# A change to a kernel

A Trainium2 kernel in Tile for eight cores. Each change is traced through the code before it is run; then its result is given, and at the end why.

## The inputs

From the reference program:

~~~python
kernel_name = 'mk_recurrent_d1_jaxref_r4_e9a0b2'
~~~

The reference program's inputs, by name, type and shape, before any split over the cores:

~~~text
L0_attn_x: bfloat16 [4, 1024, 256]
L0_attn_W_in: bfloat16 [8, 1024, 256]
L0_attn_conv_w: bfloat16 [8, 512, 4]
L0_attn_conv_b: bfloat16 [8, 512]
L0_attn_W_x: bfloat16 [8, 48, 512]
L0_attn_W_dt: bfloat16 [8, 512, 16]
L0_attn_b_dt: bfloat16 [8, 512]
L0_attn_A_log: bfloat16 [8, 512, 16]
L0_attn_D_par: bfloat16 [8, 512]
L0_attn_W_out: bfloat16 [8, 256, 512]
L0_ffn_Wr: bfloat16 [256, 8]
L0_ffn_W1: bfloat16 [8, 256, 1024]
L0_ffn_b1: bfloat16 [8, 1024]
L0_ffn_W2: bfloat16 [8, 1024, 256]
L0_ffn_b2: bfloat16 [8, 256]
~~~

## The kernel

This version passes the check below.

~~~python
from collections import deque
from contextlib import ExitStack
from concourse import mybir, bass
from concourse.libnrt import get_dma_mask_from_physical, logical_to_physical_core_id, PhysicalAddress
from concourse.masks import make_identity
BF = mybir.dt.bfloat16
F = mybir.dt.float32
ACT = mybir.ActivationFunctionType
OP = mybir.AluOpType
POOL = mybir.EngineType.Pool
DEPTH, T, TC, NCH = 8, 1024, 512, 2
NS = 16
FMAX = 3.4028234663852886e38
LIM = 1048576.0
XLIM = 1e24
MANUAL = {mybir.EngineType.Activation, mybir.EngineType.PE, mybir.EngineType.DVE}
def input_shard_spec():
    row = ("core_a", "core_b")
    return {
        "L0_attn_x": (row, None, None),
        "L0_attn_conv_w": (None, "hbm", None),
        "L0_attn_conv_b": (None, "hbm"),
        "L0_attn_W_dt": (None, "hbm", None),
        "L0_attn_b_dt": (None, "hbm"),
        "L0_attn_A_log": (None, "hbm", None),
        "L0_attn_D_par": (None, "hbm"),
    }
def kernel(tc, ins, outs):
    nc = tc.nc
    V, S, G, PE, SY = nc.vector, nc.scalar, nc.gpsimd, nc.tensor, nc.sync
    I = {k[3:]: v for k, v in ins.items()}
    I = {k.replace("attn_", "").replace("ffn_", ""): v for k, v in I.items()}
    out = outs[0]
    hs = SY.partition_id() % 2
    hv = V.partition_id() % 2
    with ExitStack() as st:
        cst = st.enter_context(tc.sbuf_pool(name="cst", bufs=1))
        dram = st.enter_context(tc.tile_pool(name="dr", bufs=1, space=bass.MemoryType.DRAM))
        ps = st.enter_context(tc.psum_pool(name="ps", bufs=3))
        psb = st.enter_context(tc.psum_pool(name="psb", bufs=3))
        psy = st.enter_context(tc.psum_pool(name="psy", bufs=1))
        def cl_tile(shape, dt, name):
            return ps.tile(shape, dt, name=name, tag="cl")
        idb = cst.tile([128, 128], BF, name="idb")
        make_identity(nc, idb[:])
        idf = cst.tile([128, 128], F, name="idf")
        make_identity(nc, idf[:])
        onec = cst.tile([128, 1], BF, name="onec")
        V.memset(onec[:], 1.0)
        ones = cst.tile([1, 128], BF, name="ones")
        V.memset(ones[:], 1.0)
        pown = cst.tile([1, NCH, TC], F, name="pown")
        ppar = cst.tile([1, NCH, TC], F, name="ppar")
        x32 = cst.tile([128, 2, T], F, name="x32")
        xb = cst.tile([128, 2, 3 + T], BF, name="xb")
        xto = cst.tile([128, 4, 256], BF, name="xto")
        gate = cst.tile([128, 4, 256], BF, name="gate")
        acc = cst.tile([128, 4, 256], F, name="acc")
        xob = cst.tile([128, 2, 4, 128], BF, name="xob")
        oh = cst.tile([128, 4, 8], F, name="oh")
        b1c = cst.tile([128, 8, 8], F, name="b1c")
        ur = cst.tile([128, NCH, 2, TC], BF, name="ur")
        yr = cst.tile([128, NCH, 2, TC], BF, name="yr")
        dB_d = [dram.tile([128 * 8193], BF, name=f"dB_d{i}") for i in range(2)]
        C_d = [dram.tile([16, TC], BF, name=f"C_d{i}") for i in range(2)]
        every = cst.tile([128, 8, 512], BF, name="every")
        every0 = dram.tile([8, 128, 512], BF, name="every0")
        def full(d, r):
            return d[0:128 * r].rearrange("(k r) -> k r", r=r)
        def diag(d, r):
            return d[:].rearrange("(k r) -> k r", r=r + 1)[:, 0:r].rearrange("k (n m) -> k n m", m=128)[:, :, 0]
        rt = st.enter_context(tc.sbuf_pool(name="rt", bufs=1))
        wt = st.enter_context(tc.sbuf_pool(name="wt", bufs=2))
        w1p = st.enter_context(tc.sbuf_pool(name="w1p", bufs=1))
        wt3 = st.enter_context(tc.sbuf_pool(name="wt3", bufs=3))
        cc = st.enter_context(tc.collective(replica_groups=[list(range(8))], shared_outs=[ur[:], yr[:], every[:], every0[:], ppar[:]], sems=8))
        def exchange(dst, src, sem):
            for arm in tc.SwitchCoreId([POOL], n=128):
                pd = logical_to_physical_core_id(arm.logical ^ 1, 0, trn_type="TRN2")
                mask = get_dma_mask_from_physical(arm.pa.phys, pd)
                pa = PhysicalAddress.from_phys(pd)
                cc.remote_dma(dst, src, remote_sem=sem, pid=pa.pnc, routing_id=pa.rid, dma_engine_mask=mask)
            cc.wait_inc(sem, bin(mask).count("1"), acquire=[dst])
        def prep_load(l):
            wi = w1p.tile([128, 4, 256], BF, name="wi")
            for j in range(2):
                SY.dma_start(wi[:, j, :], I["W_in"][l, bass.ds(hs * 256 + j * 128, 128), :])
                SY.dma_start(wi[:, 2 + j, :], I["W_in"][l, bass.ds(hs * 256 + 512 + j * 128, 128), :])
            cw = w1p.tile([128, 2, 4], BF, name="cw")
            SY.dma_start(cw[:], I["conv_w"][l].rearrange("(b p) r -> p b r", p=128))
            al = w1p.tile([128, 2, 16], BF, name="al")
            SY.dma_start(al[:], I["A_log"][l].rearrange("(b p) r -> p b r", p=128))
            vec = w1p.tile([128, 3, 2], BF, name="vec")
            for j, nm in enumerate(("conv_b", "b_dt", "D_par")):
                SY.dma_start(vec[:, j, :], I[nm][l].rearrange("(b p) -> p b", p=128))
            wd = w1p.tile([128, 2, 16], BF, name="wd")
            SY.dma_start(wd[:], I["W_dt"][l].rearrange("(b p) r -> p b r", p=128))
            wo = w1p.tile([128, 2, 2, 256], BF, name="wo")
            wx = w1p.tile([48, 2, 256], BF, name="wx")
            for s in range(2):
                off = hs * 256 if s == 0 else hs * (-256) + 256
                SY.dma_start(wx[:, s, :], I["W_x"][l, :, bass.ds(off, 256)])
                for db in range(2):
                    SY.dma_start(wo[:, db, s, :], I["W_out"][l, db * 128:(db + 1) * 128, bass.ds(off, 256)])
            return wi, cw, al, vec, wd, wo, wx
        def prep(l, W, loads):
            wi, cw, al, vec, wd, wo, wx = loads
            bias = wt.tile([128, 2, 2], F, name="bias")
            G.tensor_copy(bias[:], vec[:, 0:2, :])
            W["bias"] = bias
            dcw = w1p.tile([128, 8, 128], BF, name="dcw")
            for b in range(2):
                G.tensor_tensor(dcw[:, 4 * b:4 * b + 4], idb[:].unsqueeze(1).to_broadcast([128, 4, 128]), cw[:, b, :].unsqueeze(2).to_broadcast([128, 4, 128]), OP.mult)
            A = wt.tile([128, 2, NS], F, name="A")
            S.activation(A[:], al[:], ACT.Exp)
            G.tensor_scalar(A[:], A[:], -1.0, None, OP.mult)
            W["A"] = A
            dD = wt3.tile([128, 2, 128], BF, name="dD")
            G.tensor_tensor(dD[:], idb[:].unsqueeze(1).to_broadcast([128, 2, 128]), vec[:, 2, :].unsqueeze(2).to_broadcast([128, 2, 128]), OP.mult)
            W["dD"] = dD
            yield 1
            wxt = wt.tile([128, 4, 49], BF, name="wxt")
            V.memset(wxt[:, :, 48:49], 1.0)
            p = cl_tile([128, 4, 48], BF, "p_wx")
            for q in range(4):
                PE.transpose(p[:, q, :], wx[:, q // 2, (q % 2) * 128:(q % 2 + 1) * 128], idb[0:48, 0:48])
            S.activation(wxt[:, :, 0:48], p[:], ACT.Copy)
            W["wxt"] = wxt
            yield 1
            wdt = wt.tile([16, 2, 128], BF, name="wdt")
            p = cl_tile([16, 2, 128], BF, "p_wd")
            for cb in range(2):
                PE.transpose(p[:, cb, :], wd[:, cb, :], idb[:])
            S.activation(wdt[:], p[:], ACT.Copy)
            W["wdt"] = wdt
            yield 1
            wz = wt.tile([128, 2, 2, 128], BF, name="wz")
            p = cl_tile([128, 2, 2, 128], BF, "p_wz")
            for db in range(2):
                for cb in range(2):
                    PE.transpose(p[:, db, cb, :], wi[:, 2 + cb, db * 128:(db + 1) * 128], idb[:])
            S.activation(wz[:], p[:], ACT.Copy)
            W["wz"] = wz
            yield 1
            wk = wt.tile([128, 2, 2, 4, 128], BF, name="wk")
            for db in range(2):
                for cb in range(2):
                    p = cl_tile([128, 4, 128], F, "p_wk")
                    for k in range(4):
                        PE.matmul(p[:, k, :], wi[:, cb, db * 128:(db + 1) * 128], dcw[:, cb * 4 + k, :], start=True, stop=True)
                    S.activation(wk[:, db, cb], p[:], ACT.Copy)
                    yield 1
            W["wk"] = wk
            wot = wt3.tile([128, 4, 2, 128], BF, name="wot")
            p = cl_tile([128, 4, 2, 128], BF, "p_wo")
            for q in range(4):
                for db in range(2):
                    PE.transpose(p[:, q, db, :], wo[:, db, q // 2, (q % 2) * 128:(q % 2 + 1) * 128], idb[:])
                if q == 1:
                    yield 1
            S.activation(wot[:], p[:], ACT.Copy)
            W["wot"] = wot
            yield 1
        def router():
            xo32 = rt.tile([128, 2, 4, 128], F, name="xo32")
            for db in range(2):
                V.tensor_copy(xo32[:, db].rearrange("p (c b) k -> p c b k", b=2), x32[:, db, :].rearrange("p (c h k b) -> p c h b k", h=2, k=128, b=2)[:, :, bass.ds(hv, 1), :, :].squeeze(2))
            G.tensor_copy(xob[:], xo32[:])
            wr32 = rt.tile([128, 2, 8], F, name="wr32")
            V.tensor_copy(wr32[:], wr[:])
            pl = cl_tile([128, 4, 8], F, "pl")
            for c in range(4):
                for db in range(2):
                    PE.matmul(pl[:, c, :], xo32[:, db, c, :], wr32[:, db, :], start=(db == 0), stop=(db == 1))
            lg = rt.tile([128, 4, 8], F, name="lg")
            V.tensor_copy(lg[:], pl[:])
            mx = rt.tile([128, 4], F, name="mx")
            V.reduce_max(mx[:], lg[:], axis=mybir.AxisListType.X)
            mxb = mx[:].unsqueeze(2).to_broadcast([128, 4, 8])
            yield 1
            sh = rt.tile([128, 4, 8], F, name="sh")
            V.tensor_tensor(sh[:], lg[:], mxb, OP.subtract)
            S.activation(sh[:], sh[:], ACT.Exp)
            sm = rt.tile([128, 4], F, name="sm")
            V.reduce_sum(sm[:], sh[:], axis=mybir.AxisListType.X)
            pm = rt.tile([128, 4], F, name="pm")
            V.reciprocal(pm[:], sm[:])
            rank = rt.tile([128, 4, 8], F, name="rank")
            for e in range(8):
                V.memset(rank[:, :, e], float(8 - e))
            V.tensor_tensor(oh[:], lg[:], mxb, OP.is_ge)
            V.tensor_tensor(oh[:], oh[:], rank[:], OP.mult)
            V.reduce_max(mx[:], oh[:], axis=mybir.AxisListType.X)
            V.tensor_tensor(oh[:], oh[:], mxb, OP.is_equal)
            V.tensor_tensor(oh[:], oh[:], pm[:].unsqueeze(2).to_broadcast([128, 4, 8]), OP.mult)
            yield 1
            pb = cl_tile([128, 8, 8], BF, "pb")
            for fb in range(8):
                PE.transpose(pb[:, fb, :], b1r[:, fb * 128:(fb + 1) * 128], idb[0:8, 0:8])
            V.tensor_copy(b1c[:], pb[:])
            yield 1
        with ExitStack() as s1:
            p1 = s1.enter_context(tc.sbuf_pool(name="p1", bufs=1))
            xt = p1.tile([128, 8, 256], BF, name="xt")
            for q in range(2):
                SY.dma_start(xt[:, 4 * q:4 * q + 4, :], I["x"][0].rearrange("(t p) d -> p t d", p=128)[:, 4 * q:4 * q + 4, :])
            loads0 = prep_load(0)
            for c in range(NCH):
                SY.dma_start(xto[:, 2 * c:2 * c + 2, :], I["x"][0, bass.ds(hs * 256 + c * TC, 256), :].rearrange("(p b) d -> p b d", b=2))
            wr = rt.tile([128, 2, 8], BF, name="wr")
            SY.dma_start(wr[:], I["Wr"][:, :].rearrange("(b p) e -> p b e", p=128))
            b1r = rt.tile([8, 1024], BF, name="b1r")
            SY.dma_start(b1r[:], I["b1"][:, :])
            z = p1.tile([128, 4096], BF, name="zeros")
            G.memset(z[:], 0.0)
            for d in dB_d:
                for hh in range(2):
                    SY.dma_start(full(d, 8192)[:, hh * 4096:(hh + 1) * 4096], z[:])
            st6 = p1.tile([128, 8, 6], F, name="st6")
            mv = p1.tile([128, 8, 2], F, name="mv")
            for t in range(8):
                V.bn_stats(st6[:, t, :], xt[:, t, :])
                V.bn_aggr(mv[:, t, :], st6[:, t, :])
            rstd = p1.tile([128, 8], F, name="rstd")
            V.tensor_scalar(rstd[:], mv[:, :, 1], 1e-5, None, OP.add)
            S.activation(rstd[:], rstd[:], ACT.Ln)
            S.activation(rstd[:], rstd[:], ACT.Exp, scale=-0.5)
            xn = p1.tile([128, 8, 256], F, name="xn")
            for t in range(8):
                V.tensor_scalar(xn[:, t, :], xt[:, t, :], mv[:, t, 0:1], rstd[:, t:t + 1], OP.subtract, OP.mult)
            V.memset(xb[:, :, 0:3], 0.0)
            for q in range(2):
                for db in range(2):
                    pt = cl_tile([128, 512], F, "pt")
                    for j in range(4):
                        PE.transpose(pt[:, j * 128:(j + 1) * 128], xn[:, 4 * q + j, db * 128:(db + 1) * 128], idf[:])
                    S.activation(xb[:, db, 3 + q * 512:3 + (q + 1) * 512], pt[:], ACT.Copy)
                    V.tensor_copy(x32[:, db, q * 512:(q + 1) * 512], pt[:])
            Ws = {0: {}}
            for _ in prep(0, Ws[0], loads0):
                pass
        apool = st.enter_context(tc.sbuf_pool(name="apool", bufs=7))
        hpool = st.enter_context(tc.sbuf_pool(name="hpool", bufs=7))
        ctp = st.enter_context(tc.sbuf_pool(name="ctp", bufs=5))
        qp = st.enter_context(tc.sbuf_pool(name="qp", bufs=3))
        cl = st.enter_context(tc.sbuf_pool(name="cl", bufs=2))
        c1 = st.enter_context(tc.sbuf_pool(name="c1", bufs=1))
        def pre(l, c, W, R):
            i = l * NCH + c
            t0 = c * TC
            R["W"] = W
            u = cl.tile([128, 2, TC], BF, name="u")
            px = [cl_tile([128, TC], F, f"px{cb}") for cb in range(2)]
            for db in range(2):
                for cb in range(2):
                    for k in range(4):
                        PE.matmul(px[cb][:], W["wk"][:, db, cb, k, :], xb[:, db, t0 + k:t0 + k + TC], start=(k == 0 and db == 0), stop=(k == 3 and db == 1))
                    if db == 0 or cb == 0:
                        yield 1
            zs = cl.tile([128, 2, TC], BF, name="zs")
            pz = [cl_tile([128, TC], F, f"pz{cb}") for cb in range(2)]
            for cb in range(2):
                S.activation(u[:, cb], px[cb][:], ACT.Silu, bias=W["bias"][:, 0, cb:cb + 1])
            hold[0] = 1
            for cb in range(2):
                for db in range(2):
                    PE.matmul(pz[cb][:], W["wz"][:, db, cb, :], xb[:, db, 3 + t0:3 + t0 + TC], start=(db == 0), stop=(db == 1))
                if cb == 0:
                    yield 3
            for cb in range(2):
                S.activation(zs[:, cb], pz[cb][:], ACT.Silu)
            hold[0] = 0
            yield 2
            V.tensor_scalar(u[:], u[:], LIM, None, OP.min)
            exchange(ur[:, c], u[:], cc.sems[c])
            R["u"], R["zs"] = u, zs
            yield 6
            us = [u[:, 0, :], u[:, 1, :], ur[:, c, 0, :], ur[:, c, 1, :]]
            pd = cl_tile([49, TC], F, "pd")
            for q in range(4):
                PE.matmul(pd[:], W["wxt"][:, q, :], us[q], start=(q == 0), stop=(q == 3))
            xd = cl.tile([49, TC], BF, name="xd")
            R["xd"] = xd
            pbt = cl_tile([128, 4, NS], F, "pbt")
            for kb in range(4):
                for q in range(4):
                    PE.matmul(pbt[:, kb, :], us[q][:, kb * 128:(kb + 1) * 128], W["wxt"][:, q, 16:32], start=(q == 0), stop=(q == 3))
                if kb == 1:
                    yield 1
            V.tensor_scalar(xd[:], pd[:], LIM, -LIM, OP.min, OP.max)
            cd, dd = C_d[i % 2], dB_d[i % 2]
            SY.dma_start(cd[:], xd[32:48, :])
            yield 1
            bt = c1.tile([128, 4, NS], BF, name="bt")
            V.tensor_scalar(bt[:], pbt[:], LIM, -LIM, OP.min, OP.max)
            SY.dma_start(diag(dd, 8192), bt[:].rearrange("p b n -> p (b n)"))
            dl = cl.tile([128, 2, TC], BF, name="dl")
            pdt = [cl_tile([128, TC], F, f"pdt{cb}") for cb in range(2)]
            for cb in range(2):
                PE.matmul(pdt[cb][:], W["wdt"][:, cb, :], xd[0:16, :], start=True, stop=True)
            for cb in range(2):
                S.activation(dl[:, cb], pdt[cb][:], ACT.Softplus, bias=W["bias"][:, 1, cb:cb + 1])
            yield 1
            R["dB"] = []
            R["cb"] = []
            for q in range(4):
                dB = qp.tile([128, 4, 4, 128], BF, name="dB")
                if i == 0 and q == 0:
                    V.tensor_tensor(dB[:], idb[:].unsqueeze(1).unsqueeze(1).to_broadcast([128, 4, 4, 128]), bt[:, :, 0:4].unsqueeze(3).to_broadcast([128, 4, 4, 128]), OP.mult)
                else:
                    SY.dma_start(dB[:], full(dd, 8192).rearrange("p (b n m) -> p b n m", n=16, m=128)[:, :, 4 * q:4 * q + 4, :])
                R["dB"].append(dB)
                ct = qp.tile([128, 4, TC], BF, name="cbt")
                SY.dma_start(ct[:], cd[4 * q:4 * q + 4, :].unsqueeze(0).to_broadcast([128, 4, TC]))
                R["cb"].append(ct)
            yield 6
            du = c1.tile([128, 2, TC], BF, name="du")
            V.tensor_tensor(du[:], dl[:], u[:], OP.mult)
            R["dl"] = dl
            yield 1
            pT = cl_tile([128, 2, 4, 128], BF, "pT")
            for cb in range(2):
                for kb in range(4):
                    PE.transpose(pT[:, cb, kb, :], du[:, cb, kb * 128:(kb + 1) * 128], idb[:])
            duT = cl.tile([128, 2, 4, 128], BF, name="duT")
            S.activation(duT[:], pT[:], ACT.Copy)
            R["duT"] = duT
            yield 1
        def mass(l, c, R):
            xa = c1.tile([49, TC], BF, name="xa")
            S.activation(xa[:], R["xd"][:], ACT.Abs)
            yield 1
            pm_ = cl_tile([1, TC], F, "pmass")
            for cb in range(2):
                PE.matmul(pm_[:], onec[:], R["zs"][:, cb, :], start=(cb == 0), stop=False)
            PE.matmul(pm_[:], onec[0:49], xa[:], start=False, stop=True)
            yield 2
            if l == 0:
                S.activation(pown[:, c, :], pm_[:], ACT.Copy)
            else:
                ms = c1.tile([1, TC], F, name="ms")
                S.activation(ms[:], pm_[:], ACT.Copy)
                G.tensor_tensor(pown[:, c, :], pown[:, c, :], ms[:], OP.add)
            if l == DEPTH - 1:
                exchange(ppar[:, c], pown[:, c], cc.sems[6 + c])
            yield 1
        def post(l, c, R):
            W, py = R["W"], R["py"]
            xf = c1.tile([128, 2, 2, 128], F, name="xf")
            t0 = c * TC
            yg = c1.tile([128, 2, TC], BF, name="yg")
            for cb in range(2):
                V.scalar_tensor_tensor(yg[:, cb], R["zs"][:, cb], LIM, py[:, cb], OP.min, OP.mult)
            exchange(yr[:, c], yg[:], cc.sems[2 + c])
            yield 7
            ys = [yg[:, 0, :], yg[:, 1, :], yr[:, c, 0, :], yr[:, c, 1, :]]
            po = [cl_tile([128, TC], F, f"po{db}") for db in range(2)]
            for db in range(3):
                if db < 2:
                    for q in range(4):
                        PE.matmul(po[db][:], W["wot"][:, q, db, :], ys[q], start=(q == 0), stop=(q == 3))
                if db > 0 and l == DEPTH - 1:
                    own = "p (h k b) -> p h b k"
                    V.tensor_tensor(xf[:, db - 1].unsqueeze(1), po[db - 1][:].rearrange(own, h=2, b=2)[:, bass.ds(hv, 1)], x32[:, db - 1, t0:t0 + TC].rearrange(own, h=2, b=2)[:, bass.ds(hv, 1)], OP.add)
                elif db > 0:
                    V.tensor_tensor(x32[:, db - 1, t0:t0 + TC], po[db - 1][:], x32[:, db - 1, t0:t0 + TC], OP.add)
                    V.tensor_scalar(xb[:, db - 1, 3 + t0:3 + t0 + TC], x32[:, db - 1, t0:t0 + TC], XLIM, -XLIM, OP.min, OP.max)
                yield 1
            if l == DEPTH - 1:
                yield from final(c, xf)
        def moe_load(e):
            w1 = c1.tile([128, 2, 1024], BF, name="w1")
            w2 = c1.tile([128, 8, 256], BF, name="w2")
            b2 = c1.tile([1, 256], BF, name="b2")
            SY.dma_start(w1[:], I["W1"][e].rearrange("(b p) f -> p b f", p=128))
            SY.dma_start(w2[:], I["W2"][e].rearrange("(b p) f -> p b f", p=128))
            SY.dma_start(b2[:], I["b2"][e:e + 1, :])
            return w1, w2, b2
        def moe(e, loads):
            w1, w2, b2 = loads
            h = c1.tile([128, 8, 512], BF, name="h")
            for fb in range(8):
                ph = cl_tile([128, 512], F, "ph")
                for db in range(2):
                    PE.matmul(ph[:], w1[:, db, fb * 128:(fb + 1) * 128], xob[:, db].rearrange("p c k -> p (c k)"), start=(db == 0), stop=(db == 1))
                S.activation(h[:, fb, :], ph[:], ACT.Gelu, bias=b1c[:, fb, e:e + 1])
                hold[0] = 1 if fb < 7 else 0
                yield 1
            for c in range(4):
                po = cl_tile([128, 256], F, "po")
                for fb in range(8):
                    PE.matmul(po[:], h[:, fb, c * 128:(c + 1) * 128], w2[:, fb, :], start=(fb == 0), stop=False)
                    if fb == 3:
                        yield 1
                PE.matmul(po[:], ones[:], b2[:], start=False, stop=True)
                yield 1
                if e == 0:
                    V.tensor_scalar(acc[:, c, :], po[:], oh[:, c, e:e + 1], None, OP.mult)
                else:
                    V.scalar_tensor_tensor(acc[:, c, :], po[:], oh[:, c, e:e + 1], acc[:, c, :], OP.mult, OP.add)
                yield 1
            if e == 7:
                S.activation(gate[:], acc[:], ACT.Silu)
        def keep(c):
            init = 0.0 if c == 0 else pown[:, c - 1, TC - 1:TC]
            V.tensor_tensor_scan(pown[:, c, :], pown[:, c, :], ppar[:, c, :], init, OP.max, OP.max)
            ok = c1.tile([1, 2, 128], BF, name="ok")
            V.tensor_scalar(ok[:].unsqueeze(1), pown[:, c, :].rearrange("p (h k b) -> p h b k", h=2, b=2)[:, bass.ds(hv, 1), :, :], 0.99 * LIM, None, OP.is_lt)
            yield 1
            pk = cl_tile([128, 2], F, "pk")
            for b in range(2):
                PE.matmul(pk[:, b:b + 1], ok[:, b, :], onec[0:1], start=True, stop=True)
            yield 2
            kp = c1.tile([128, 2], F, name="kp")
            V.tensor_copy(kp[:], pk[:])
            for b in range(2):
                V.tensor_scalar(gate[:, 2 * c + b, :], gate[:, 2 * c + b, :], kp[:, b:b + 1], None, OP.mult)
            yield 1
        def final(c, xf):
            t0 = c * TC
            pf = cl_tile([128, 2, 256], F, "pf")
            for b in range(2):
                for db in range(2):
                    PE.transpose(pf[:, b, db * 128:(db + 1) * 128], xf[:, db, b, :], idf[:])
            yield 2
            s = c1.tile([128, 2, 256], F, name="sfin")
            o = c1.tile([128, 2, 256], BF, name="o")
            for b in range(2):
                V.scalar_tensor_tensor(s[:, b], pf[:, b], FMAX, gate[:, 2 * c + b, :], OP.min, OP.mult)
                V.scalar_tensor_tensor(o[:, b], s[:, b], -FMAX, xto[:, 2 * c + b, :], OP.max, OP.add)
            ev = every[:] if c else every0[:].rearrange("r p f -> p r f")
            inc = cc.remote_dma_broadcast_einops(ev, o[:].rearrange("p b d -> p (b d)"), remote_sem=cc.sems[4 + c], repeat="R p f -> S p R f")
            cc.wait_inc(cc.sems[4 + c], inc, acquire=[ev])
            for b in range(4):
                (SY if b % 2 == 0 else S).dma_start(out[b, t0:t0 + TC, :].rearrange("(r p b) d -> p r (b d)", r=2, b=2), ev[:, 2 * b:2 * b + 2])
            yield 1
        hold = [0]
        class Side:
            def __init__(self, *gens):
                self.q, self.wait = deque(gens), 0
            def step(self):
                if self.wait > 0:
                    self.wait -= 1
                    return False
                while self.q:
                    d = next(self.q[0], None)
                    if d is None:
                        self.q.popleft()
                        continue
                    self.wait = d - 1
                    return True
                return False
            def drain(self):
                while self.q:
                    self.wait = 0
                    self.step()
        n = DEPTH * NCH
        LA, LAG, LB, NSTEP = 12, 6, 1, 32
        Rs = {0: {}}
        order = [(q, cb, j) for q in range(4) for cb in range(2) for j in range(4)]
        def emit_exp(i, s):
            R = Rs[i]
            q, cb, j = order[s]
            if j % 2 == 0:
                R.setdefault("a", {})[s // 2] = apool.tile([128, 2, TC], F, name="a")
            S.activation(R["a"][s // 2][:, j % 2, :], R["dl"][:, cb, :], ACT.Exp, scale=R["W"]["A"][:, cb, 4 * q + j:4 * q + j + 1])
        def emit_b(i, s):
            R = Rs[i]
            q, cb, j = order[s]
            bp = psb.tile([128, TC], F, name="bp")
            for kb in range(4):
                PE.matmul(bp[:, kb * 128:(kb + 1) * 128], R["duT"][:, cb, kb, :], R["dB"][q][:, kb, j, :], start=True, stop=True)
            R.setdefault("bs", {})[s] = bp
        def emit_y(i, s):
            R = Rs[i]
            q, cb, j = order[s]
            if s == 0:
                R["py"] = psy.tile([128, 2, TC], F, name="py")
            py = R["py"]
            if q == 0 and j == 0:
                PE.matmul(py[:, cb, :], R["W"]["dD"][:, cb, :], R["u"][:, cb, :], start=True, stop=False)
            PE.matmul(py[:, cb, :], idb[:], R["ct"].pop(s), start=False, stop=(q == 3 and j == 3))
        with tc.manual_schedule(engines=MANUAL):
            Side(pre(0, 0, Ws[0], Rs[0])).drain()
            exp_at, y_q = [0, 0], deque()
            hc = ml = None
            ploads = prep_load(1)
            b_at = [0, 0]
            moe_at = {2 * e + 1: e for e in range(7)} | {14: 7}
            def advance_exp(i, s, most):
                while most > 0:
                    ei, es = exp_at
                    if ei >= n or ei * NSTEP + es > i * NSTEP + s + LA or ei not in Rs or "dl" not in Rs[ei]:
                        return
                    emit_exp(ei, es)
                    es += 1
                    exp_at[:] = [ei, es] if es < NSTEP else [ei + 1, 0]
                    most -= 1
            def advance_b(i, s):
                while b_at[0] * NSTEP + b_at[1] <= i * NSTEP + s + LB:
                    bi, bs = b_at
                    if bi >= n or bi not in Rs or "duT" not in Rs[bi]:
                        return
                    emit_b(bi, bs)
                    bs += 1
                    b_at[:] = [bi, bs] if bs < NSTEP else [bi + 1, 0]
            for i in range(n):
                l, c = divmod(i, NCH)
                chain, fill = [], []
                fill.append(mass(l, c, Rs[i]))
                if i > 0:
                    def late(i=i):
                        yield 2 * LAG
                        while any(a == i - 1 for a, _ in y_q):
                            yield 1
                        yield from post(*divmod(i - 1, NCH), Rs[i - 1])
                    chain.append(late())
                if i == 0:
                    fill.append(router())
                if c == 0 and l + 1 < DEPTH:
                    Ws[l + 1] = {}
                    fill.insert(0, prep(l + 1, Ws[l + 1], ploads))
                elif c == 1 and l + 2 < DEPTH:
                    ploads = prep_load(l + 2)
                if i + 1 in moe_at:
                    ml = moe_load(moe_at[i + 1])
                if i in moe_at:
                    fill.insert(0, moe(moe_at[i], mloads))
                mloads = ml
                if i + 1 < n:
                    ln, cn = divmod(i + 1, NCH)
                    Rs[i + 1] = {}
                    chain.append(pre(ln, cn, Ws[ln], Rs[i + 1]))
                if i == n - 1:
                    fill += [keep(0), keep(1)]
                chain, fill = Side(*chain), Side(*fill)
                if i == 0:
                    chain.wait = fill.wait = 12
                    advance_exp(0, 0, LA)
                new = cl.tile([128, 2, NS], F, name="hc")
                for s in range(NSTEP):
                    q, cb, j = order[s]
                    if not hold[0]:
                        advance_exp(i, s, 3 if s == 0 and i == 0 else 2)
                    while exp_at[0] < i or exp_at[0] == i and exp_at[1] <= s:
                        advance_exp(i, s, 1)
                    if s == NSTEP - 1:
                        chain.drain()
                        fill.drain()
                    R = Rs[i]
                    advance_b(i, s)
                    busy = s < NSTEP - 1 and chain.step()
                    if j % 2 == 0:
                        H = hpool.tile([128, 2, TC], BF, name="H")
                    init = 0.0 if c == 0 else hc[:, cb, 4 * q + j:4 * q + j + 1]
                    V.tensor_tensor_scan(H[:, j % 2, :], R["a"][s // 2][:, j % 2, :], R["bs"].pop(s)[:], init, OP.mult, OP.add)
                    if j % 2 == 1:
                        R["a"].pop(s // 2)
                        if c < NCH - 1:
                            G.tensor_copy(new[:, cb, 4 * q + j - 1:4 * q + j + 1], H[:, :, TC - 1])
                        ct = ctp.tile([128, 2, TC], BF, name="ct")
                        (V if i == n - 1 and s >= NSTEP - 3 else G).tensor_tensor(ct[:], H[:], R["cb"][q][:, j - 1:j + 1, :], OP.mult)
                        R.setdefault("ct", {})
                        for k in range(2):
                            R["ct"][s - 1 + k] = ct[:, k, :]
                            y_q.append((i, s - 1 + k))
                    most = 2
                    while y_q and most > 0:
                        yi, ys_ = y_q[0]
                        if i * NSTEP + s - (yi * NSTEP + ys_) < LAG or (ys_ < 4 and yi == i and s < LAG + 3):
                            break
                        y_q.popleft()
                        emit_y(yi, ys_)
                        most -= 1
                    if s < NSTEP - 1:
                        busy = chain.step() or busy
                        if not busy or s % 3 == 0:
                            fill.step()
                hc = new
            while y_q:
                emit_y(*y_q.popleft())
            Side(post(DEPTH - 1, 1, Rs[n - 1])).drain()
~~~

## The check

Each version is built for the chip and then run in the instruction-level simulator with its race detector on. The run must end, and the outputs must be finite and agree with the reference within bounds. A version can fail by a data race, a semaphore race, a deadlock, NaN or inf, wrong values, a read of memory that it has not written, or a refusal by the build. The simulator fills memory that was never written with NaN and refuses most reads of bytes that still belong to an earlier tile. Tile gives a tile its slot at its first write; tiles of one tag take their slots in the order in which the code first writes them, while other ready work may be reordered; a deadlock over slots is found when the kernel is built. The race detector takes semaphore waits and drains, with what follows from them, as order. Queue order serves between TensorE's matmuls and transposes, except in the row-tile case below; on another engine it does not order a compute instruction's write after an earlier compute instruction's read, whatever the distance. It also counts as data races, when nothing orders them, two engines on one PSUM bank and 32-partition quadrant, reads included; two matmuls from different row tiles of one tiling mode into one bank and quadrant; and two Pool instructions in which different Q7 cores both read or both write the same 16 partitions, the cores being counted from each operand's start partition. A wait on an engine's compute instruction covers its earlier compute instructions. Most reads of SBUF or PSUM bytes last written under another tensor's name are refused, padding included.

## Change 1, to the kernel above

~~~diff
--- before.py
+++ after.py
@@ -13,6 +13,7 @@
 FMAX = 3.4028234663852886e38
 LIM = 1048576.0
 XLIM = 1e24
+BIG, AMIN = 1e30, 1e-27
 MANUAL = {mybir.EngineType.Activation, mybir.EngineType.PE, mybir.EngineType.DVE}
 def input_shard_spec():
     row = ("core_a", "core_b")
@@ -37,7 +38,7 @@
         cst = st.enter_context(tc.sbuf_pool(name="cst", bufs=1))
         dram = st.enter_context(tc.tile_pool(name="dr", bufs=1, space=bass.MemoryType.DRAM))
         ps = st.enter_context(tc.psum_pool(name="ps", bufs=3))
-        psb = st.enter_context(tc.psum_pool(name="psb", bufs=3))
+        psb = st.enter_context(tc.psum_pool(name="psb", bufs=2))
         psy = st.enter_context(tc.psum_pool(name="psy", bufs=1))
         def cl_tile(shape, dt, name):
             return ps.tile(shape, dt, name=name, tag="cl")
@@ -54,8 +55,8 @@
         x32 = cst.tile([128, 2, T], F, name="x32")
         xb = cst.tile([128, 2, 3 + T], BF, name="xb")
         xto = cst.tile([128, 4, 256], BF, name="xto")
-        gate = cst.tile([128, 4, 256], BF, name="gate")
-        acc = cst.tile([128, 4, 256], F, name="acc")
+        acc = cst.tile([128, 4, 256], BF, name="acc")
+        gate = acc
         xob = cst.tile([128, 2, 4, 128], BF, name="xob")
         oh = cst.tile([128, 4, 8], F, name="oh")
         b1c = cst.tile([128, 8, 8], F, name="b1c")
@@ -113,7 +114,7 @@
                 G.tensor_tensor(dcw[:, 4 * b:4 * b + 4], idb[:].unsqueeze(1).to_broadcast([128, 4, 128]), cw[:, b, :].unsqueeze(2).to_broadcast([128, 4, 128]), OP.mult)
             A = wt.tile([128, 2, NS], F, name="A")
             S.activation(A[:], al[:], ACT.Exp)
-            G.tensor_scalar(A[:], A[:], -1.0, None, OP.mult)
+            G.tensor_scalar(A[:], A[:], -1.0, -AMIN, OP.mult, OP.min)
             W["A"] = A
             dD = wt3.tile([128, 2, 128], BF, name="dD")
             G.tensor_tensor(dD[:], idb[:].unsqueeze(1).to_broadcast([128, 2, 128]), vec[:, 2, :].unsqueeze(2).to_broadcast([128, 2, 128]), OP.mult)
@@ -240,9 +241,9 @@
             for _ in prep(0, Ws[0], loads0):
                 pass
         apool = st.enter_context(tc.sbuf_pool(name="apool", bufs=7))
-        hpool = st.enter_context(tc.sbuf_pool(name="hpool", bufs=7))
-        ctp = st.enter_context(tc.sbuf_pool(name="ctp", bufs=5))
-        qp = st.enter_context(tc.sbuf_pool(name="qp", bufs=3))
+        hpool = st.enter_context(tc.sbuf_pool(name="hpool", bufs=4))
+        ctp = st.enter_context(tc.sbuf_pool(name="ctp", bufs=6))
+        qp = st.enter_context(tc.sbuf_pool(name="qp", bufs=4))
         cl = st.enter_context(tc.sbuf_pool(name="cl", bufs=2))
         c1 = st.enter_context(tc.sbuf_pool(name="c1", bufs=1))
         def pre(l, c, W, R):
@@ -305,8 +306,8 @@
             R["cb"] = []
             for q in range(4):
                 dB = qp.tile([128, 4, 4, 128], BF, name="dB")
-                if i == 0 and q == 0:
-                    V.tensor_tensor(dB[:], idb[:].unsqueeze(1).unsqueeze(1).to_broadcast([128, 4, 4, 128]), bt[:, :, 0:4].unsqueeze(3).to_broadcast([128, 4, 4, 128]), OP.mult)
+                if i == 0 and q < 2:
+                    (V if q == 0 else G).tensor_tensor(dB[:], idb[:].unsqueeze(1).unsqueeze(1).to_broadcast([128, 4, 4, 128]), bt[:, :, 4 * q:4 * q + 4].unsqueeze(3).to_broadcast([128, 4, 4, 128]), OP.mult)
                 else:
                     SY.dma_start(dB[:], full(dd, 8192).rearrange("p (b n m) -> p b n m", n=16, m=128)[:, :, 4 * q:4 * q + 4, :])
                 R["dB"].append(dB)
@@ -316,6 +317,13 @@
             yield 6
             du = c1.tile([128, 2, TC], BF, name="du")
             V.tensor_tensor(du[:], dl[:], u[:], OP.mult)
+            if c > 0:
+                a0 = cl.tile([128, 2, NS], F, name="a0")
+                V.tensor_tensor(a0[:], W["A"][:], dl[:, :, 0:1].to_broadcast([128, 2, NS]), OP.mult)
+                S.activation(a0[:], a0[:], ACT.Exp)
+                R["a0"] = a0
+                R["inj"] = cl.tile([128, 2, NS], BF, name="inj")
+            V.memset(dl[:, :, 0:1], BIG)
             R["dl"] = dl
             yield 1
             pT = cl_tile([128, 2, 4, 128], BF, "pT")
@@ -345,12 +353,11 @@
                 exchange(ppar[:, c], pown[:, c], cc.sems[6 + c])
             yield 1
         def post(l, c, R):
-            W, py = R["W"], R["py"]
+            W = R["W"]
             xf = c1.tile([128, 2, 2, 128], F, name="xf")
             t0 = c * TC
-            yg = c1.tile([128, 2, TC], BF, name="yg")
-            for cb in range(2):
-                V.scalar_tensor_tensor(yg[:, cb], R["zs"][:, cb], LIM, py[:, cb], OP.min, OP.mult)
+            emit_yg(l * NCH + c, 1)
+            yg = R["yg"]
             exchange(yr[:, c], yg[:], cc.sems[2 + c])
             yield 7
             ys = [yg[:, 0, :], yg[:, 1, :], yr[:, c, 0, :], yr[:, c, 1, :]]
@@ -455,34 +462,45 @@
                     self.wait = 0
                     self.step()
         n = DEPTH * NCH
-        LA, LAG, LB, NSTEP = 12, 6, 1, 32
+        LA, LAG, LB, NSTEP, NPAIR = 12, 6, 1, 32, 16
         Rs = {0: {}}
-        order = [(q, cb, j) for q in range(4) for cb in range(2) for j in range(4)]
+        order = [(q, cb, j) for cb in range(2) for q in range(4) for j in range(4)]
         def emit_exp(i, s):
             R = Rs[i]
             q, cb, j = order[s]
             if j % 2 == 0:
                 R.setdefault("a", {})[s // 2] = apool.tile([128, 2, TC], F, name="a")
             S.activation(R["a"][s // 2][:, j % 2, :], R["dl"][:, cb, :], ACT.Exp, scale=R["W"]["A"][:, cb, 4 * q + j:4 * q + j + 1])
-        def emit_b(i, s):
+        def emit_b(i, p):
             R = Rs[i]
-            q, cb, j = order[s]
-            bp = psb.tile([128, TC], F, name="bp")
-            for kb in range(4):
-                PE.matmul(bp[:, kb * 128:(kb + 1) * 128], R["duT"][:, cb, kb, :], R["dB"][q][:, kb, j, :], start=True, stop=True)
-            R.setdefault("bs", {})[s] = bp
+            bp = psb.tile([128, 2, TC], F, name="bp")
+            for k in range(2):
+                q, cb, j = order[2 * p + k]
+                for kb in range(4):
+                    carry = kb == 0 and i % NCH > 0
+                    PE.matmul(bp[:, k, kb * 128:(kb + 1) * 128], R["duT"][:, cb, kb, :], R["dB"][q][:, kb, j, :], start=True, stop=not carry)
+                    if carry:
+                        PE.matmul(bp[:, k, 0:1], idb[:], R["inj"][:, cb, 4 * q + j:4 * q + j + 1], start=False, stop=True)
+            R.setdefault("bs", {})[p] = bp
+        def emit_inj(i, cb, hc):
+            R = Rs[i]
+            V.tensor_tensor(R["inj"][:, cb], R["a0"][:, cb], hc[:, cb], OP.mult)
         def emit_y(i, s):
             R = Rs[i]
             q, cb, j = order[s]
-            if s == 0:
-                R["py"] = psy.tile([128, 2, TC], F, name="py")
-            py = R["py"]
             if q == 0 and j == 0:
-                PE.matmul(py[:, cb, :], R["W"]["dD"][:, cb, :], R["u"][:, cb, :], start=True, stop=False)
-            PE.matmul(py[:, cb, :], idb[:], R["ct"].pop(s), start=False, stop=(q == 3 and j == 3))
+                R["py"] = psy.tile([128, TC], F, name="py")
+                PE.matmul(R["py"][:], R["W"]["dD"][:, cb, :], R["u"][:, cb, :], start=True, stop=False)
+            PE.matmul(R["py"][:], idb[:], R["ct"].pop(s), start=False, stop=(q == 3 and j == 3))
+        def emit_yg(i, cb):
+            R = Rs[i]
+            if cb == 0:
+                R["yg"] = cl.tile([128, 2, TC], BF, name="yg")
+            V.scalar_tensor_tensor(R["yg"][:, cb], R["zs"][:, cb], LIM, R["py"][:], OP.min, OP.mult)
+            gated.add((i, cb))
         with tc.manual_schedule(engines=MANUAL):
             Side(pre(0, 0, Ws[0], Rs[0])).drain()
-            exp_at, y_q = [0, 0], deque()
+            exp_at, y_q, gated, late_yg = [0, 0], deque(), set(), []
             hc = ml = None
             ploads = prep_load(1)
             b_at = [0, 0]
@@ -496,14 +514,14 @@
                     es += 1
                     exp_at[:] = [ei, es] if es < NSTEP else [ei + 1, 0]
                     most -= 1
-            def advance_b(i, s):
-                while b_at[0] * NSTEP + b_at[1] <= i * NSTEP + s + LB:
+            def advance_b(i, p):
+                while b_at[0] * NPAIR + b_at[1] <= i * NPAIR + p + LB:
                     bi, bs = b_at
                     if bi >= n or bi not in Rs or "duT" not in Rs[bi]:
                         return
                     emit_b(bi, bs)
                     bs += 1
-                    b_at[:] = [bi, bs] if bs < NSTEP else [bi + 1, 0]
+                    b_at[:] = [bi, bs] if bs < NPAIR else [bi + 1, 0]
             for i in range(n):
                 l, c = divmod(i, NCH)
                 chain, fill = [], []
@@ -542,37 +560,46 @@
                     q, cb, j = order[s]
                     if not hold[0]:
                         advance_exp(i, s, 3 if s == 0 and i == 0 else 2)
-                    while exp_at[0] < i or exp_at[0] == i and exp_at[1] <= s:
-                        advance_exp(i, s, 1)
-                    if s == NSTEP - 1:
-                        chain.drain()
-                        fill.drain()
                     R = Rs[i]
-                    advance_b(i, s)
-                    busy = s < NSTEP - 1 and chain.step()
-                    if j % 2 == 0:
+                    p = s // 2
+                    if s % 2 == 0:
+                        while exp_at[0] < i or exp_at[0] == i and exp_at[1] <= s + 1:
+                            advance_exp(i, s, 1)
+                        if s == 2 and c > 0:
+                            emit_inj(i, 1, hc)
+                        if s == NSTEP - 2:
+                            chain.drain()
+                            fill.drain()
+                            if c + 1 < NCH:
+                                emit_inj(i + 1, 0, new)
+                        advance_b(i, p)
+                        busy = s < NSTEP - 2 and chain.step()
                         H = hpool.tile([128, 2, TC], BF, name="H")
-                    init = 0.0 if c == 0 else hc[:, cb, 4 * q + j:4 * q + j + 1]
-                    V.tensor_tensor_scan(H[:, j % 2, :], R["a"][s // 2][:, j % 2, :], R["bs"].pop(s)[:], init, OP.mult, OP.add)
-                    if j % 2 == 1:
-                        R["a"].pop(s // 2)
+                        flat = "p k t -> p (k t)"
+                        V.tensor_tensor_scan(H[:].rearrange(flat), R["a"].pop(p)[:].rearrange(flat), R["bs"].pop(p)[:].rearrange(flat), 0.0, OP.mult, OP.add)
                         if c < NCH - 1:
-                            G.tensor_copy(new[:, cb, 4 * q + j - 1:4 * q + j + 1], H[:, :, TC - 1])
+                            G.tensor_copy(new[:, cb, 4 * q + j:4 * q + j + 2], H[:, :, TC - 1])
                         ct = ctp.tile([128, 2, TC], BF, name="ct")
-                        (V if i == n - 1 and s >= NSTEP - 3 else G).tensor_tensor(ct[:], H[:], R["cb"][q][:, j - 1:j + 1, :], OP.mult)
-                        R.setdefault("ct", {})
+                        (V if i == n - 1 and s >= NSTEP - 4 else G).tensor_tensor(ct[:], H[:], R["cb"][q][:, j:j + 2, :], OP.mult)
                         for k in range(2):
-                            R["ct"][s - 1 + k] = ct[:, k, :]
-                            y_q.append((i, s - 1 + k))
-                    most = 2
-                    while y_q and most > 0:
-                        yi, ys_ = y_q[0]
-                        if i * NSTEP + s - (yi * NSTEP + ys_) < LAG or (ys_ < 4 and yi == i and s < LAG + 3):
-                            break
-                        y_q.popleft()
-                        emit_y(yi, ys_)
-                        most -= 1
-                    if s < NSTEP - 1:
+                            R.setdefault("ct", {})[s + k] = ct[:, k, :]
+                            y_q.append((i, s + k))
+                        while late_yg:
+                            emit_yg(*late_yg.pop())
+                        most = 4
+                        while y_q and most > 0:
+                            yi, ys_ = y_q[0]
+                            before = (yi, 0) if ys_ == 16 else (yi - 1, 1)
+                            if i * NSTEP + s - (yi * NSTEP + ys_) < LAG - 1 or ys_ % 16 == 0 and before[0] >= 0 and before not in gated:
+                                break
+                            y_q.popleft()
+                            emit_y(yi, ys_)
+                            if ys_ == 15:
+                                late_yg.append((yi, 0))
+                            most -= 1
+                    else:
+                        busy = s < NSTEP - 2 and chain.step()
+                    if s < NSTEP - 2:
                         busy = chain.step() or busy
                         if not busy or s % 3 == 0:
                             fill.step()
~~~

### Trace

1. Diff, hunk by hunk.
 - Constants `BIG, AMIN = 1e30, 1e-27`.
 - `psb` goes 3→2 bufs; `bp` becomes [128,2,512] F (two banks); `py` becomes [128,512] F (one bank).
 - `gate = acc`, with `acc` now bf16.
 - `A` is clamped to at most -1e-27.
 - Pools: `hpool` 7→4, `ctp` 5→6, `qp` 3→4.
 - At i=0, `dB` for q=1 is built on Pool.
 - New tiles `a0` and `inj` in `cl`; column 0 of `dl` is set to BIG.
 - `yg` moves from `c1` to `cl`, written by `emit_yg`.
 - `order` has cb outermost; `emit_b` works by pair and adds a carry matmul; new `emit_inj` and `gated`.
 - The step loop scans pairs on even s and drains the side queues at s=30.

2. PSUM space. `ps` has 3 one-bank slots, `psb` 2×2 banks, `psy` 1 bank: 3+4+1=8, the whole memory. Each `bp` matmul writes 128 columns or 1 column within one bank. The scan reads 1024 fp32 over two banks; the Trainium skill (advanced details) says one instruction may read several PSUM banks. It fits.

3. SBUF bytes per partition, small tiles padded to 32.
 - `cst`: 44480 with `gate` gone and `acc` at 2048. `rt`: 6720. `wt`: 2×6208=12416. `w1p`: 7360. `wt3`: 3×2560=7680.
 - `apool`: 7×4096=28672. `hpool`: 8192. `ctp`: 12288. `qp`: 4×8192=32768.
 - `cl`: 2×(u, zs, dl, duT, yg 2048 each, xd 1024, hc 128, a0 128, inj 64)=23168.
 - `c1`: 27808, without `yg`.
 - Sum: 211552. The SBUF page gives about 208 KiB usable. About 1.4 KB is left, and `p1` is closed before `apool` opens. It fits, narrowly.

4. Does the flattened scan separate the two rows? The second row starts at element 512 with state H[511] of the first. `V.memset(dl[:, :, 0:1], BIG)` makes the exp argument A·1e30 ≤ -1e-27·1e30 = -1000, so a=0 there. The clamp covers the smallest A; the ScalarE page gives exp(-inf)=0 for a huge one. The state is finite (u and B are capped at LIM, a≤1), so 0·H+b=b. bf16 holds 1e30. Separated.

5. Is the true `dl[0]` lost? `du` and `a0` read `dl` on V before the memset, and `R["dl"] = dl` comes after it, so no exp is written before it. The write-after-read on V is an ordinary tile dependency, which Tile tracks with its semaphores. Closed.

6. The carry. For c=1 column 0 must be a0·h+b0. `emit_b` writes columns 0–127 with start, then `bp[:, k, 0:1]` with start=False. The first matmul left the column's bit set, so the second adds. kb=1 then starts and clears the bank's bits, not its data, after the addition. k=1 is another bank. The group's stop is on a matmul that writes column 0 alone; the PSUM page says `last_mm` has no observable effect. `idb` and `inj` are both bf16, K=128. Values right; the extra bf16 rounding of a0·h is one rounding on an already-bf16 `hc`.

7. Is `inj` written before it is read?
 - cb=0: at i even, s=30, after `chain.drain()` has created `a0`, `emit_inj(i + 1, 0, new)` runs; `new[:,0]` was filled at s=0..14 because cb is now outermost. Next, `advance_b(i, 15)` reaches 16(i+1)+0 and emits pair 0 of i+1. Written first.
 - cb=1: `emit_inj(i, 1, hc)` at s=2; pair 8 is emitted at p=7, s=14. `hc[:,1]` was finished at the previous s=30.

8. `bp` slots. At p the code emits pair p+1, taking the slot of p-1, whose scan is already written. Two slots suffice. `apool`: at s the exps reach s+12, pair p+6; p..p+6 is seven tiles, and p-1 is already scanned. No cycle. The forced exp loop needs es≤s+1, within s+LA, with `dl` present after the previous drain; it ends.

9. y order and `py`.
 - At even s, ys ≤ s-5 is allowed. y14 and y15 go at s=20, and `late_yg` gets (i,0). At s=22 `emit_yg(i,0)` is written before the y loop, so y16 and y17 pass the gate. At s=30, y24 and y25 go; at the next i, s=0, 2, 4 take 26..31.
 - `late` yields 12 with two chain steps per s, so step 13 falls at s=6, where `post` runs `emit_yg(i-1,1)` before the y loop. y0 of the new i is eligible exactly there and its gate is set.
 - i=0: `before[0]` is -1, so the gate is skipped. End: 26..31 of i=15 are flushed, then `post` writes cb=1.
 - Each new `py` follows the read of the former in code, so one bank does not deadlock.

10. `ctp` and `hpool`. Outstanding ct pairs are at most p-3..p, four of six. H has only its carry copy and its ct as readers, both written in the same step. Four slots suffice.

11. `qp` with cb outermost: all four q tiles live through cb=1. `pre(i+1)` reaches its dB loads at chain step 40, s=19, when pair 10 is emitted. Loads for q=1..3 must wait for pairs 11, 13, 15. Could this lock? Between s=19 and s=30 the manual engines issue `du`, `a0` and the `pT` transposes, none reading the new dB. `dB(i+1,0)` needs only pair 9, and its first reader is the pair written at s=30 after pair 15. SY is not in MANUAL. C_d and dB_d alternate by i%2. No cycle.

12. i=0, q=1 on Pool: `bt` and `idb` are SBUF tiles, all 128 partitions from start 0; broadcast shapes [128,4,4,128] match the V form and the (b n m) layout. Legal.

13. `yg` in `cl`: two slots; cb=0 at s=22, cb=1 at s=6 of the next i, then `exchange`. Sends still follow both halves, so overwriting the peer's `yr[:, c]` still follows its last read through the peer's next `u`. The semaphore counts are unchanged.

14. `gate = acc`: `S.activation(gate, acc, Silu)` becomes in place, elementwise. Only one expert has a nonzero weight, so bf16 loses one rounding. In i=15, `keep(0)` multiplies `gate` at s=7 and `final(0)` reads it at step 25, s=12. Order kept.

15. `cl`-tagged PSUM tiles: chain and fill steps interleave as before for s<30; the drain at s=30 comes after the chain has ended at step 47 (s=23). Three live tiles remain the most.

16. Weighing: no fault followed to a failure. The riskiest new access is the carry matmul reading `inj` ahead of the next chunk, closed by `emit_inj(i + 1, 0, new)` standing before `advance_b`. Residual risks are the 1.4 KB SBUF margin and the partial stop. The forecast is a pass.

Verdict before the run: it passes the check (chance of passing: 77 in 100).

### Result

The version produced NaN or inf.

~~~text
concourse.bass_interp.WorkerFailure: Worker process crashed during simulation: 1 (exit code 1), 2 (exit code 1), 3 (exit code 1), 4 (exit code 1), 7 (exit code 1), 8 (exit code 1)
Worker 1 raised bass_rust.NonfiniteError: dt.bfloat16@dl_535_set:[[1024, 128], [1, 512]]_scaled_and_biased has 128 nonfinite elements, 0.1953125%
(The other workers' errors are in this exception's `raised`, and on stderr.)
~~~

## Trying a fix

Worker 1's message names the scaled input of an activation that reads `dl`. Its pattern `[[1024, 128], [1, 512]]` is one `cb` row, 65536 elements, of which 128 (0.1953125%) are nonfinite, one per partition: likely column 0. `V.memset(dl[:, :, 0:1], BIG)` sets that column to 1e30, and `emit_exp` multiplies it by `A`. The clamp `-AMIN` bounds `A` only near zero, so any magnitude above about 3.4e8 overflows fp32 to -inf. Step 4 allowed exp(-inf), but the check refuses the argument. No fixed `BIG` suits every `A`. A repair can give the flattened scan a zero factor at each row start without an overflowing product. Writing 0.0 into `a` after its exponentials does so whatever `A` is, and leaves `dl` true.

~~~diff
--- before.py
+++ after.py
@@ -14,5 +14,4 @@
 LIM = 1048576.0
 XLIM = 1e24
-BIG, AMIN = 1e30, 1e-27
 MANUAL = {mybir.EngineType.Activation, mybir.EngineType.PE, mybir.EngineType.DVE}
 def input_shard_spec():
@@ -115,5 +114,5 @@
             A = wt.tile([128, 2, NS], F, name="A")
             S.activation(A[:], al[:], ACT.Exp)
-            G.tensor_scalar(A[:], A[:], -1.0, -AMIN, OP.mult, OP.min)
+            G.tensor_scalar(A[:], A[:], -1.0, None, OP.mult)
             W["A"] = A
             dD = wt3.tile([128, 2, 128], BF, name="dD")
@@ -324,5 +323,4 @@
                 R["a0"] = a0
                 R["inj"] = cl.tile([128, 2, NS], BF, name="inj")
-            V.memset(dl[:, :, 0:1], BIG)
             R["dl"] = dl
             yield 1
@@ -577,5 +575,7 @@
                         H = hpool.tile([128, 2, TC], BF, name="H")
                         flat = "p k t -> p (k t)"
-                        V.tensor_tensor_scan(H[:].rearrange(flat), R["a"].pop(p)[:].rearrange(flat), R["bs"].pop(p)[:].rearrange(flat), 0.0, OP.mult, OP.add)
+                        a = R["a"].pop(p)
+                        V.memset(a[:, :, 0:1], 0.0)
+                        V.tensor_tensor_scan(H[:].rearrange(flat), a[:].rearrange(flat), R["bs"].pop(p)[:].rearrange(flat), 0.0, OP.mult, OP.add)
                         if c < NCH - 1:
                             G.tensor_copy(new[:, cb, 4 * q + j:4 * q + j + 2], H[:, :, TC - 1])
~~~

Every exponential argument is again the product `A` times the true `dl`, as in the passing kernel. Both exponentials of a pair precede the new memset in code, and Tile orders the overwrite and the scan behind them, so no slot cycle or race is added. Space is unchanged, since no tile is added. The remaining risk is a fault that the early stop hid: the carry matmul with its partial stop, its rounding, or a race later in the run. A pass is likely. Chance of passing: 80 in 100.

The patched version passed the check.

The pass confirms that the overflow is gone and that the new memset brings no race or deadlock; the patched version was not run on a chip. It cures the fault and keeps the paired scan and the carry. It gives up the sentinel, and adds one `V.memset` per pair, whose scan already needed both exponentials. No run tested dropping `AMIN` alone, so that hunk is not proven by itself.

## Why change 1 failed

The rule is that an ACTIVATE's input must be finite after scale and bias, not only its output; the message shows that the simulator tests it there. The passing kernel had no `BIG`: its scan took `init`, and `A` met only real `dl` values.

On a chip only the checker objects: the Trainium skill's ScalarE page gives −Inf after the affine → 0 for exp, the reset value wanted (not run).

The trace in hindsight. Step 4 went wrong. It computed the small end of `V.memset(dl[:, :, 0:1], BIG)` correctly (−1000), then closed the large end with "exp(-inf)=0 for a huge one". It asked only what the chip returns for an infinite argument, and not whether the check lets one arise.

What the code showed: `G.tensor_scalar(A[:], A[:], -1.0, -AMIN, OP.mult, OP.min)` sets no upper limit on |A|, and nothing before it bounds `al`. Dividing `FMAX` by `BIG` gives a largest safe |A| about 30 orders below what fp32 can hold. Step 4 should have left open whether the inputs stay under it.

Step 16 repeated the gap: it ranked the carry matmul as the riskiest new access and "the 1.4 KB SBUF margin and the partial stop" as the residual risks, leaving out this product. The patched version leaves the carry matmul and pool sizes alone and passes.

To carry over. When a sentinel is written into data that an ACTIVATE then scales, multiply it by both extremes of the scale: the product must be large enough to force the wanted result, yet stay finite in fp32 under this check, even where the function's value at infinity is right. If no sentinel meets both bounds, write the wanted result after the function instead.
